# A change to a kernel

A Trainium2 kernel in raw Bass for eight cores. Each change is traced through the code before it is run; then its result is given, and at the end why.

## The inputs

From the reference program:

~~~python
kernel_name = 'mk_recurrent_d2_jaxref_r8_0ba7a1'
~~~

The reference program's inputs, by name, type and shape, before any split over the cores:

~~~text
L0_attn_x: float32 [4, 256, 512]
L0_attn_wq: float32 [512, 512]
L0_attn_wk: float32 [512, 512]
L0_attn_wv: float32 [512, 512]
L0_attn_wo: float32 [512, 512]
L0_ffn_gate_w: float32 [8, 512]
L0_ffn_gate_b: float32 [8]
L0_ffn_expert_w: float32 [8, 512, 512]
L0_ffn_expert_b: float32 [8, 512]
L1_attn_w_qkv: float32 [768, 512]
L1_attn_b_qkv: float32 [768]
L1_attn_w_dense: float32 [512, 512]
L1_attn_b_dense: float32 [512]
L1_ffn_router_w: float32 [4, 512]
L1_ffn_A: float32 [4, 16, 512]
L1_ffn_B: float32 [4, 512, 16]
~~~

## The kernel

This version passes the check below. Parts that the changes do not touch are left out, as marked.

~~~python
from collections import namedtuple
from contextlib import ExitStack
import numpy as np
import concourse.bass as bass
from concourse import mybir
from concourse.alu_op_type import AluOpType as ALU
F32 = mybir.dt.float32
F16 = mybir.dt.float16
BF16 = mybir.dt.bfloat16
U32 = mybir.dt.uint32
ACT = mybir.ActivationFunctionType
AX = mybir.AxisListType
CORES = 8
BATCH, SEQ, C = 4, 256, 512
P = 128
TILES = SEQ // P
CH = C // P
QT = (TILES, 1)
HEADS, HD = 32, 16
KV_HEADS = 8
GROUP = 4
PAIRS = GROUP // 2
GROUPS = HEADS // GROUP
BLK = 64
MAXROW = 3 * HD
FLAG = MAXROW + 2
BIG = 32768.0
VW = 2 * HD + 1
EXPERTS = 8
RANK, LORA = 16, 4
LORA_SCALE = 16.0 / RANK ** 0.5
EPS = 1e-5
NEG = -1e30
STEPS = 3 * CH
FIRST = 5
XS, WS = 16.0, 128.0
OUT = 1.0 / (XS * WS)
W_QKV0, W_QKV1 = 1536, 768
LATE = W_QKV0 // 512
ROUTER_AT = EXPERTS
A_AT = EXPERTS + LORA
W_SMALL = A_AT + LORA * RANK
SLOTS = 6
SLOT = 1024
ROPE0, COS1, SIN1, IOTA, SHUT, GATE_B, IDENT = 0, 6, 38, 70, 78, 79, 87
W_CONST = IDENT + P
B_EXP, B_O, B_Q, B_KV = 0, 32, 64, 96
Turn = namedtuple("Turn", "layer group n")
def build(nc, a):
    ctx = ExitStack()
    with ctx:
        def sb(name, shape, dt=F32):
            return ctx.enter_context(nc.sbuf_tensor(name, shape, dt))
        def ps(name, shape, dt=F32):
            return ctx.enter_context(nc.psum_tensor(name, shape, dt))
        w_qkv0 = sb("w_qkv0", [P, 2, CH, W_QKV0], F16)
# ... lines 57 to 62 left out
        bias = sb("bias", [P, 2, 512], F16)
        slots = sb("slots", [P, SLOTS, SLOT])
        const = sb("const", [P, W_CONST])
# ... lines 66 to 71 left out
        ones = sb("ones", [P, P], F16)
# ... lines 73 to 76 left out
        xn = sb("xn", [P, TILES, C])
# ... lines 78 to 81 left out
        mv = sb("mv", [P, TILES, 2])
        var_eps = sb("var_eps", [P, TILES])
        rstd = sb("rstd", [P, TILES])
        xT = sb("xT", [P, 2, CH, SEQ], F16)
# ... lines 86 to 91 left out
        kT = [sb(f"kT{i}", [P, PAIRS, 2, SEQ], F16) for i in range(2)]
        kT1 = w_exp[:, :, :, 0:512].rearrange("p a c (r n) -> p (a c) r n", r=2)
        qT1 = w_exp[:, :, :, 512:1024].rearrange("p a c (j n) -> p (a c) j n", j=PAIRS)[:, :, :, 0:P]
        qmT = sb("qmT", [P, PAIRS, SEQ], F16)
        p32 = sb("p32", [P, 4 * 512])
        rot, cosx = p32, p32[:, W_QKV1:2 * W_QKV1]
        p_hi = [sb(f"p_hi{i}", [P, 3 * 512], F16) for i in range(2)]
        p_lo = sb("p_lo", [P, 3 * 512], F16)
        recip = sb("recip", [P, TILES, GROUP])
        attn = [sb(f"attn{l}", [P, QT[l], P]) for l in range(2)]
        logits = [sb(f"logits{l}", [P, QT[l], 8]) for l in range(2)]
        top = [sb(f"top{l}", [P, QT[l], 8]) for l in range(2)]
        top_at = [sb(f"top_at{l}", [P, QT[l], 8], U32) for l in range(2)]
        top_f = [sb(f"top_f{l}", [P, QT[l], 2]) for l in range(2)]
# ... lines 106 to 117 left out
        psBW = ps("psBW", [P, 4, 512])
        psB, psW = psBW[:, 0:3, :], psBW[:, 3, :]
        psS = ps("psS", [P, 2, 512])
        psT = ps("psT", [P, 512])
        psO = ps("psO", [P, 512])
        tT = psT[:, :].bitcast(F16)
        o_ps = psO[:, 0:TILES * GROUP * (HD + 1)].rearrange("p (t h v) -> p t h v", t=TILES, h=GROUP)
        both = """x_in xn bn mv var rstd xt_ps xt_hi xt_lo proj small rope v_hi v_lo qk_hi qk_again qk_lo cleared logits top top_at top_f
            attn at_ps at_hi at_lo out th gated weighed"""
        one = """const x_out w_hi w_lo ones made masks rot cosx swap flags
            mid_raw chosen chosen_T chosenT ffn_bias ffn_in expert mixed resid
            t1 q_t k_t s_ps s_max t2 qm_t st p32 p_hi p_lo p_lo_rest pv recip
            r_bias r_exp r_first r_sel r_eg r_sum r_rec r_gate mid mid_hi mid_lo mid_ps midT delta v_ps final
            queries1 keys1 q_in k_in off_diag"""
        names = one.split() + [n + l for n in both.split() for l in "01"] + [f"staged{i}" for i in range(SLOTS)]
        s = {n: ctx.enter_context(nc.semaphore("s_" + n)) for n in names}
        block = ctx.enter_context(nc.Block())
        pieces, until = [], {}
        def expert_at(e):
            return (w_exp, 512 * e) if e < EXPERTS - LATE else (w_qkv0, 512 * (e - EXPERTS + LATE))
        def weight(name, dst, src, at, width):
            step = SLOT // width
            for c in range(0, CH, step):
                pieces.append((dst[:, :, c:c + step, at:at + width], src[:, c:c + step, :]))
            until[name] = len(pieces)
        def small_weight(name, dst, src):
            pieces.append((dst, src))
            until[name] = len(pieces)
        for part in range(3):
# ... lines 147 to 157 left out
        N = len(pieces)
        def piece(i):
            dst, src = pieces[i]
            slot = slots[:, i % SLOTS, :]
            if len(dst.shape) == 4:
                c, w = dst.shape[2:]
                return dst, slot[:, 0:c * w].rearrange("p (c w) -> p c w", c=c)
            return dst, slot[:, 0:dst.shape[2]]
        def staged(i):
            return s[f"staged{i % SLOTS}"], 16 * (i // SLOTS + 1)
        split_by = [until["exp1"] + k for k in range(2 * GROUPS + 1)]
        class Pieces:
            count = 0
            def until(self, up_to):
                lo, self.count = self.count, max(self.count, up_to)
                return range(lo, self.count)
        def heads(x, lo, hi):
            return x[:, lo:hi].rearrange("p (h d) -> p h d", d=HD)
        def stacks(l, t, part):
            if part == 1:
                return ks0[:, t] if l == 0 else ks1[:, t]
            return qs[0][:, t] if l == 0 else qs[1][:, 0, part // 2 * HEADS // 2:(part // 2 + 1) * HEADS // 2]
        def stacked(l, part, lo, hi):
            src = heads(rot, lo, hi)
            return src.unsqueeze(2).broadcast_to([P, KV_HEADS, 2, HD]) if l == 1 and part == 1 else src
        def turns(l):
            return [Turn(l, g, GROUPS * l + g) for g in range(GROUPS)]
        PROJ1 = {(1, 0): (0, 0, 256), (1, 1): (1, 512, 640), (0, 1): (2, 640, 768), (1, 2): (3, 256, 512)}
        def number0(t, part):
            return TILES * part + t
        def done(l, t):
            return t + 1 if l == 0 else TILES - t
        def maxima_before(n):
            return 3 * min(n, GROUPS) + 2 * max(n - GROUPS, 0)
        def score_banks(l):
            return 3 if l == 0 else 2
        EXPERT_ORDER = [(e, u) for e in range(6) for u in (1, 0)] + [(6, 1), (7, 1), (6, 0), (7, 0)]
        E = [("expert", *x) for x in EXPERT_ORDER]
        W = [("weights", i) for i in range(N + 1)]
        start = [("norm0", 0), ("norm0", 1), ("turn", 0, 0), ("turn", 0, 1), ("keep_warm", 6), W[2], W[5], ("flags",), ("proj", 0, 0, 0), ("small", 0), ("choose", 0), W[6],
                 ("proj", 0, 1, 0), ("stack", 0, 0, 0), W[7], ("proj", 0, 0, 1), ("stack", 0, 1, 0), W[8], ("proj", 0, 1, 1),
                 ("stack", 0, 0, 1), W[9], ("proj", 0, 0, 2), ("stack", 0, 1, 1), ("proj", 0, 1, 2)]
        lead = [("chosen",), W[10], ("bias", 0), ("bias", 1)]
        beside0 = [[[W[until["exp1"]], E[0]], [E[1], E[2]], []]] + [[[E[2 * k + 1]], [E[2 * k + 2]], []] for k in range(1, 6)] + [[[E[13]], [], []], [[E[14]], [], []]] + [
                   [[], [E[15]], [("gate", 1)]], [[], [], [W[until["q1"]], ("out0", 1)]], [[], [], [("gate", 0)]]]
        between = [("out0_rest", 1), ("out0", 0), ("out0_rest", 0), ("keep_warm", 5), ("weigh", 1), ("resid", 1), ("var", 1), ("weigh", 0), ("norm1", 1), ("resid", 0), ("var", 0),
                   ("turn", 1, 1), ("keep_warm", 6), ("norm1", 0), ("high", until["o1"]), W[until["o1"] - 1], ("proj", 1, 1, 0), ("turn", 1, 0), ("stack", 1, 1, 0), ("proj", 1, 1, 1), ("high", N),
# ... lines 205 to 209 left out
        OFF_PE = ("high", "norm0", "flags", "norm1", "weigh", "var", "gate", "gates", "add", "weights", "stack", "resid", "choose")
        def on_pe(x):
            return x[0] not in OFF_PE
        def out0_bank(t):
            return (3, 4)[t]
        def banked(jobs, order):
            out, i = [], 0
            for x in jobs:
                if x[0] in ("out0", "out0_rest"):
                    out.append((out0_bank(x[1]), *x))
                    continue
                out.append((order[i % len(order)], *x))
                i += on_pe(x)
            return out
        def placed(these, jobs):
            out = []
            for x, (first, second, third) in zip(these, jobs):
                nxt = 2 - x.group % 2 if x.layer == 0 else 1
                rest = banked(second + third, (nxt, 0))
                out.append([banked(first, (0,)), rest[:len(second)], rest[len(second):]])
            return out + [[[], banked(second, (0,)), banked(third, (1, 2))] for _, second, third in jobs[len(these):]]
        def program(job, run0, run1):
            for x in banked(start, (0, 1, 6, 2, 3, 4, 5, 6, 0, 1)):
                job(*x)
            run0(turns(0), beside0)
            for x in banked(between, (0, 5, 0, 6, 0, 1, 2, 5, 6, 0, 5)):
                job(*x)
            run1(turns(1))
            for x in end:
                job(*x)
        def in_flight(these, jobs):
            def turn(k):
                return these[k] if 0 <= k < len(these) else None
            return turn, len(these) + 3, placed(these, jobs), banked(lead, (0, 3, 4, 5))
        K_AT = PAIRS * SEQ
        def turned_queries(l):
            w = P * QT[l]
            return tT[:, 0:PAIRS * w].rearrange("p (j n) -> p j n", j=PAIRS)
        def turned_chunk(l):
            return psT[:, K_AT // 2:K_AT // 2 + P * QT[l]]
        def queries(x, pair):
            return qT[x.group % 2][:, pair, :] if x.layer == 0 else qT1[:, x.group, pair, :]
        def keys(x, pair):
            return kT[x.group % 2][:, pair, :, :] if x.layer == 0 else kT1[:, x.group, :, :]
        def scores_place(x):
            at = 0 if x.layer == 0 else 2 * (x.group % 2)
            return psBW[:, at:at + score_banks(x.layer), :]
        def exact_place(x):
            at, w = (0, 3 * 512) if x.layer == 0 else (2 * 512 * (x.group % 2), 2 * 512)
            return p32[:, at:at + w]
        def high_place(x):
            if x.layer == 1 and x.group % 3 == 2:
                return kT[1][:].rearrange("p j r n -> p (j r n)")
            return p_hi[x.group % (2, 3)[x.layer]][:, 0:512 * score_banks(x.layer)]
        def last_in_high_place(x):
            return x.n - 1 if x.layer == 0 or x.group < 2 else x.n - 2
        def low_place(x):
            if x.layer == 0 or x.group % 2 == 0:
                return p_lo[:, 0:512 * score_banks(x.layer)]
            return kT[0][:].rearrange("p j r n -> p (j r n)")
        SHARED = (GROUPS - 2, GROUPS - 1, TILES * GROUPS - 1)
        def low_share(x):
            w = 512 * score_banks(x.layer)
            return w if x.n not in SHARED else w // 2
        def last_in_place(x):
            return x.n if x.layer == 0 else max(GROUPS, x.n - 1)
        def chunked(x):
            return x is not None and x.group % 2 == 1
        @block.sync
        def _(sp):
            for t in range(TILES):
                sp.dma_start(x0[:, t, :], a["x"][:, t, :]).then_inc(s[f"x_in{t}"], 16)
            sp.dma_start(const[:], a["const"]).then_inc(s["const"], 16)
            for i in range(N):
                if i >= SLOTS:
                    sp.wait_ge(s["w_lo"], i - SLOTS + 1)
                sp.dma_start(piece(i)[1], pieces[i][1]).then_inc(staged(i)[0], 16)
            sp.wait_ge(s["final"], 1)
            sp.dma_start(a["out"], result).then_inc(s["x_out"], 16)
            sp.wait_ge(s["x_out"], 16)
        @block.gpsimd
        def _(pool):
            pool.memset(minus_half[:], -0.5).then_inc(s["masks"], 1)
            pool.memset(mask_qk[:], 0.0).then_inc(s["masks"], 1)
            pool.memset(mask_kq[:], 0.0).then_inc(s["masks"], 1)
            pool.wait_ge(s["masks"], 3)
            pool.affine_select(out=mask_qk[:], in_=mask_qk[:], compare_op=ALU.is_ge, fill=NEG, base=0,
                               pattern=[[-1, P]], channel_multiplier=1).then_inc(s["masks"], 1)
            pool.affine_select(out=mask_kq[:], in_=mask_kq[:], compare_op=ALU.is_ge, fill=NEG, base=0,
                               pattern=[[1, P]], channel_multiplier=-1).then_inc(s["masks"], 1)
            def clear(l):
                for t in range(TILES):
                    pool.memset(ks[l][:, t, :, MAXROW:FLAG], 1.0)
                    last = pool.memset(ks[l][:, t, :, FLAG + 1:BLK], 0.0)
                for t in range(QT[l]):
                    pool.memset(qs[l][:, t, :, MAXROW:FLAG], 0.0)
                    last = pool.memset(qs[l][:, t, :, FLAG + 1:BLK], 0.0)
                last.then_inc(s[f"cleared{l}"], 1)
            def clear_keys():
                pool.wait_ge(s["expert"], TILES)
                pool.memset(w_exp[:, :, :, 0:512].bitcast(F32), 0.0).then_inc(s["off_diag"], 1)
            clear(0)
            def rms(l, lo, hi, count):
                pool.wait_ge(s[f"var{l}"], count)
                pool.tensor_tensor(rstd[:, lo:hi], var_eps[:, lo:hi], minus_half[:, lo:hi], ALU.pow).then_inc(s[f"rstd{l}"], 1)
            def job(_, kind, *at):
                if kind == "var":
                    t, = at
                    rms(1, t, t + 1, done(1, t))
                elif kind == "stack":
                    l, t, part = at
                    if l == 0:
                        m = number0(t, part)
                        lo, hi = 512 * m, 512 * (m + 1)
                    else:
                        m, lo, hi = PROJ1[t, part]
                    pool.wait_ge(s[f"qk_hi{l}"], m + 1)
                    dst, src, low = stacks(l, t, part), stacked(l, part, lo, hi), (2 if part == 1 else 1) * HD
                    pool.tensor_tensor(dst[..., low:low + HD], src, dst[..., 0:HD], ALU.subtract).then_inc(s[f"qk_lo{l}"], 1)
            def low_parts(x):
                w = low_share(x)
                pool.wait_ge(s["p32"], x.n + 1)
                if x.n:
                    pool.wait_ge(s["pv"], last_in_place(x))
                pool.tensor_tensor(low_place(x)[:, 0:w], exact_place(x)[:, 0:w], high_place(x)[:, 0:w],
                                   ALU.subtract).then_inc(s["p_lo"], 1)
            def run0(these, jobs):
                turn, count, jobs, ahead = in_flight(these, jobs)
                for k in range(count):
                    if turn(k - 1) is not None:
                        low_parts(turn(k - 1))
                    for x in sum(jobs[k], []) if k < len(jobs) else []:
                        job(*x)
                    if k == 2:
                        clear_keys()
            def run1(these):
                for x in these:
                    low_parts(x)
# ... lines 348 to 352 left out
        def _(act):
            so_far = Pieces()
            def split(up_to):
                for i in so_far.until(up_to):
                    act.wait_ge(*staged(i))
                    if i == until[f"exp{EXPERTS - LATE - 1}"]:
                        act.wait_ge(s["v_ps"], TILES)
                    dst, src = piece(i)
                    act.activation(dst[:, 0], src, ACT.Copy, scale=WS).then_inc(s["w_hi"], 1)
            def job(bank, kind, *at):
                ps = bank_of[bank]
                half = ps.bitcast(F16)
                if kind in ("weights", "high"):
                    split(*at)
                elif kind == "turn":
                    l, t = at
                    act.wait_ge(s[f"xt_ps{l}"], done(l, t))
                    act.activation(xT[:, 0, :, t * P:(t + 1) * P], ps.rearrange("p (c n) -> p c n", c=CH),
                                   ACT.Copy, scale=XS).then_inc(s[f"xt_hi{l}"], 1)
                elif kind == "proj":
                    l, t, part = at
                    if l == 0 and part < 2:
                        m = number0(t, part)
                        act.wait_ge(s["proj0"], m + 1)
                        act.wait_ge(s["const"], 16)
                        src2 = ps.rearrange("p (n two) -> p n two", two=2)
                        dst2 = rot[:, 512 * m:512 * (m + 1)].rearrange("p (n two) -> p n two", two=2)
                        act.activation(dst2[:, :, 0], src2[:, :, 1], ACT.Copy, scale=rope0[:, t, 1:2])
                        act.activation(dst2[:, :, 1], src2[:, :, 0], ACT.Copy, scale=rope0[:, t, 2:3]).then_inc(s["rot"], 1)
                    elif l == 0:
                        act.wait_ge(s["v_ps"], t + 1)
                        act.activation(vs[0][:, t, :, 0:HD], heads(ps, 0, 512), ACT.Copy, scale=OUT).then_inc(s["v_hi0"], 1)
                    elif part == 1:
                        act.wait_ge(s["proj1"], PROJ1[t, part][0] + 1)
                        act.activation(vs[1][:, t, :, 0:HD], heads(ps, 128, 256), ACT.Copy, scale=OUT).then_inc(s["v_hi1"], 1)
                elif kind == "stack":
                    l, t, part = at
# ... lines 390 to 394 left out
                    dst = stacks(l, t, part)
                    act.wait_ge(s[f"rope{l}"], m + 1)
                    act.activation(dst[..., 0:HD], stacked(l, part, lo, hi), ACT.Copy).then_inc(s[f"qk_hi{l}"], 1)
                    j = 1 if part == 1 else 2
                    act.activation(dst[..., j * HD:(j + 1) * HD], stacked(l, part, lo, hi), ACT.Copy).then_inc(s[f"qk_again{l}"], 1)
                elif kind == "chosen":
                    act.wait_ge(s["chosen_T"], 1)
# ... lines 402 to 428 left out
            def turned(x):
                act.wait_ge(s["t1"], x.n + 1)
                act.activation(qT[x.group % 2][:], turned_queries(x.layer), ACT.Copy).then_inc(s["q_t"], 1)
            def with_maxima(x):
                act.wait_ge(s["t2"], x.n + 1)
                act.activation(qmT[:, :, 0:P * QT[x.layer]], turned_queries(x.layer), ACT.Copy).then_inc(s["qm_t"], 1)
# ... lines 435 to 449 left out
            def chunk_hi(x):
                l, c = x.layer, x.group // 2
                act.wait_ge(s[f"at_ps{l}"], c + 1)
                act.activation(aT[l][:, 0, c, :], turned_chunk(l), ACT.Copy, scale=XS).then_inc(s[f"at_hi{l}"], 1)
            def run0(these, jobs):
                turn, count, jobs, ahead = in_flight(these, jobs)
                turned(these[0])
                for x in ahead:
                    job(*x)
                for k in range(count):
                    mine = jobs[k] if k < len(jobs) else [[], [], []]
                    if turn(k - 1) is not None:
                        softmax(turn(k - 1), 0)
                    if turn(k) is not None and turn(k + 1) is not None:
                        turned(turn(k + 1))
                    if turn(k - 1) is not None:
                        softmax(turn(k - 1), 1)
                    for x in mine[0]:
                        job(*x)
                    if k < GROUPS:
                        split(split_by[2 * k + 1])
                    if turn(k) is not None:
                        with_maxima(turn(k))
                    if chunked(turn(k - 3)):
                        chunk_hi(turn(k - 3))
                    for x in mine[1]:
                        job(*x)
                    if k < GROUPS:
                        split(split_by[2 * k + 2])
                    for x in mine[2]:
                        job(*x)
            def run1(these):
# ... lines 482 to 494 left out
                chunk_hi(these[GROUPS - 1])
            act.wait_ge(s["masks"], 1)
            act.activation(r_bias[:], minus_half[:, 0:1], ACT.Exp)
            program(job, run0, run1)
        @block.vector
        def _(dve):
            def wait_alone(name, value):
                dve.wait_ge(s["const"], 16)
                dve.wait_ge(s[name], value)
            so_far = Pieces()
            def split(up_to):
                for i in so_far.until(up_to):
                    dst, src = piece(i)
                    dve.wait_ge(s["w_hi"], i + 1)
                    dve.scalar_tensor_tensor(out=dst[:, 1], in0=src, scalar=WS, in1=dst[:, 0],
                                             op0=ALU.mult, op1=ALU.subtract).then_inc(s["w_lo"], 1)
            def norm_stats(l, t):
                dve.bn_stats(stats[:, t, :], x0[:, t, :]).then_inc(s[f"bn{l}"], 1)
            def norm_var(l, lo, hi, count):
                dve.wait_ge(s[f"bn{l}"], count)
                for t in range(lo, hi):
                    dve.bn_aggr(mv[:, t, :], stats[:, t, :]).then_inc(s[f"mv{l}"], 1)
                dve.wait_ge(s[f"mv{l}"], count)
                dve.tensor_scalar(var_eps[:, lo:hi], mv[:, lo:hi, 1], EPS, None, ALU.add).then_inc(s[f"var{l}"], 1)
            def norm_x(l, t):
                dve.wait_ge(s[f"rstd{l}"], done(l, t))
                dve.tensor_scalar(xn[:, t, :], x0[:, t, :], mv[:, t, 0:1], rstd[:, t:t + 1],
                                  ALU.subtract, ALU.mult).then_inc(s[f"xn{l}"], 1)
            def largest(l):
                wait_alone(f"logits{l}", QT[l])
                for t in range(QT[l]):
                    dve.max(top[l][:, t, :], logits[l][:, t, :]).then_inc(s[f"top{l}"], 1)
                wait_alone(f"top{l}", QT[l])
                for t in range(QT[l]):
                    dve.max_index(top_at[l][:, t, :], top[l][:, t, :], logits[l][:, t, :]).then_inc(s[f"top_at{l}"], 1)
                dve.wait_ge(s[f"top_at{l}"], QT[l])
                dve.tensor_copy(top_f[l][:], top_at[l][:, :, 0:2]).then_inc(s[f"top_f{l}"], 1)
            def gate_logits(ps):
                dve.wait_ge(s["small0"], 1)
                for t in range(TILES):
                    dve.scalar_tensor_tensor(out=logits[0][:, t, :], in0=ps[:, EXPERTS * t:EXPERTS * (t + 1)], scalar=OUT,
                                             in1=gate_bias, op0=ALU.mult, op1=ALU.add).then_inc(s["logits0"], 1)
            def choose():
                largest(0)
                dve.wait_ge(s["top_f0"], 1)
                for t in range(TILES):
                    dve.tensor_scalar(chosen[:, t, :], iota8, top_f[0][:, t, 0:1], None, ALU.is_equal)
                    last = dve.tensor_scalar(chosen16[:, t, :], iota8, top_f[0][:, t, 0:1], None, ALU.is_equal)
                last.then_inc(s["chosen"], 1)
            def router_logits(ps):
                dve.wait_ge(s["small1"], 1)
                dve.tensor_scalar(logits[1][:, 0, 0:LORA], ps[:, 0:LORA], OUT, None, ALU.mult).then_inc(s["logits1"], 1)
                dve.tensor_copy(mid[:], ps[:, LORA:LORA + LORA * RANK]).then_inc(s["mid_raw"], 1)
            def route():
                largest(1)
                dve.tensor_scalar(r_bias[:], top[1][:, :, 0], -1.0, None, ALU.mult).then_inc(s["r_bias"], 1)
                dve.wait_ge(s["top_f1"], 1)
                dve.tensor_scalar(r_sel[:], iota8[:, 0:LORA], top_f[1][:, 0, 0:1], None, ALU.is_equal).then_inc(s["r_first"], 1)
                dve.wait_ge(s["r_first"], 1)
                dve.scalar_tensor_tensor(out=r_sel[:], in0=iota8[:, 0:LORA], scalar=top_f[1][:, 0, 1:2], in1=r_sel[:],
                                         op0=ALU.is_equal, op1=ALU.add).then_inc(s["r_sel"], 1)
            def gates():
# ... lines 557 to 573 left out
                dve.tensor_tensor(mid16[:, 1, :], mid[:], mid16[:, 0, :], ALU.subtract).then_inc(s["mid_lo"], 1)
            def flags():
                for l in range(2):
                    n_k = (HEADS, 2 * KV_HEADS)[l]
                    dve.tensor_copy(ks[l][:, 0, :, FLAG], shut.broadcast_to([P, n_k]))
                    dve.memset(ks[l][:, 1, :, FLAG], 0.0)
                    if l == 0:
                        dve.memset(qs[l][:, 0, :, FLAG], 0.0)
                    last_ = dve.memset(qs[l][:, QT[l] - 1, :, FLAG], BIG)
                last_.then_inc(s["flags"], 1)
            def job(bank, kind, *at):
                ps = bank_of[bank]
# ... lines 586 to 593 left out
                    norm_var(1, t, t + 1, done(1, t))
                elif kind == "norm1":
                    norm_x(1, *at)
                elif kind == "turn":
                    l, t = at
                    tok = slice(t * P, (t + 1) * P)
                    dve.wait_ge(s[f"xt_hi{l}"], done(l, t))
                    dve.scalar_tensor_tensor(out=xT[:, 1, :, tok], in0=ps.rearrange("p (c n) -> p c n", c=CH), scalar=XS,
                                             in1=xT[:, 0, :, tok], op0=ALU.mult, op1=ALU.subtract).then_inc(s[f"xt_lo{l}"], 1)
                elif kind == "small":
                    (gate_logits, router_logits)[at[0]](ps)
                elif kind == "choose":
                    (choose, route)[at[0]]()
                elif kind == "gates":
                    gates()
                elif kind == "proj":
                    l, t, part = at
                    if l == 0 and part < 2:
                        m = number0(t, part)
                        dst = rot[:, 512 * m:512 * (m + 1)]
                        dve.wait_ge(s["rot"], number0(t, part) + 1)
                        dve.scalar_tensor_tensor(out=dst, in0=ps, scalar=rope0[:, t, 0:1], in1=dst,
                                                 op0=ALU.mult, op1=ALU.add).then_inc(s["rope0"], 1)
                    if l == 1:
                        n_h, half = KV_HEADS if part == 1 else HEADS // 2, HD // 2
# ... lines 619 to 624 left out
                        for lo in (0, half):
                            hi = half - lo
                            last_ = dve.tensor_tensor(dst[:, :, lo:lo + half], heads(ps, 0, w)[:, :, hi:hi + half],
                                                      sin1[:, t, lo:lo + half].unsqueeze(1).broadcast_to([P, n_h, half]), ALU.mult)
                        last_.then_inc(s["swap"], 1)
                        dve.tensor_tensor(heads(cosx, at_lo, at_hi), heads(ps, 0, w),
                                          cos1[:, t, :].unsqueeze(1).broadcast_to([P, n_h, HD]), ALU.mult).then_inc(s["cosx"], 1)
# ... lines 632 to 689 left out
            def k_turned(x):
                dve.wait_ge(s["q_t"], x.n + 1)
                dst, src = kT[x.group % 2], tT[:, K_AT:K_AT + PAIRS * SEQ].rearrange("p (j n) -> p j n", j=PAIRS)
                dve.tensor_copy(dst[0:BLK, :, 0, :], src[0:BLK])
                dve.tensor_copy(dst[BLK:P, :, 1, :], src[BLK:P]).then_inc(s["k_t"], 1)
            def maxima(x):
                at, first, q = maxima_before(x.n), GROUP * x.group, qs[x.layer]
                for j in range(score_banks(x.layer)):
                    dve.wait_ge(s["s_ps"], at + j + 1)
                    if x.layer == 0 and j == 0:
                        out, src = q[:, 0, first:first + GROUP, MAXROW], psS[:, at % 2, :].rearrange("p (h k) -> p h k", h=GROUP)
                    else:
                        pair = j - (x.layer == 0)
                        out = q[:, QT[x.layer] - 1, first + PAIRS * pair:first + PAIRS * (pair + 1), MAXROW]
                        src = psS[:, (at + j) % 2, :].rearrange("p (h k) -> p h k", h=PAIRS)
                    dve.tensor_reduce(out, src, AX.X, ALU.max, negate=True).then_inc(s["s_max"], 1)
# ... lines 706 to 719 left out
            def low_rest(x):
                lo, hi = low_share(x), 512 * score_banks(x.layer)
                dve.wait_ge(s["p32"], x.n + 1)
                dve.wait_ge(s["pv"], last_in_place(x))
                dve.tensor_tensor(low_place(x)[:, lo:hi], exact_place(x)[:, lo:hi], high_place(x)[:, lo:hi],
                                  ALU.subtract).then_inc(s["p_lo_rest"], 1)
            def chunk_lo(x):
                l, c = x.layer, x.group // 2
                dve.wait_ge(s[f"at_hi{l}"], c + 1)
                dve.scalar_tensor_tensor(out=aT[l][:, 1, c, :], in0=turned_chunk(l), scalar=XS, in1=aT[l][:, 0, c, :],
                                         op0=ALU.mult, op1=ALU.subtract).then_inc(s[f"at_lo{l}"], 1)
            def run0(these, jobs):
                turn, count, jobs, ahead = in_flight(these, jobs)
                k_turned(these[0])
                for x in ahead:
                    job(*x)
                for k in range(count):
                    mine = jobs[k] if k < len(jobs) else [[], [], []]
                    if turn(k) is not None:
                        maxima(turn(k))
                        if turn(k + 1) is not None:
                            k_turned(turn(k + 1))
                    for x in mine[0]:
                        job(*x)
                    if k == GROUPS - 1:
                        low_rest(turn(k - 1))
                    if k < GROUPS:
                        split(split_by[2 * k + 1])
                    if turn(k - 2) is not None:
                        outputs(turn(k - 2))
                    if k == GROUPS:
                        low_rest(turn(k - 1))
                    if chunked(turn(k - 3)):
                        chunk_lo(turn(k - 3))
                    for x in mine[1]:
                        job(*x)
                    if k < GROUPS:
                        split(split_by[2 * k + 2])
                    for x in mine[2]:
                        job(*x)
# ... lines 760 to 783 left out
            dve.memset(logits[1][:, :, LORA:8], NEG)
            dve.memset(ones[:], XS).then_inc(s["ones"], 1)
            for t in range(TILES):
                dve.wait_ge(s[f"x_in{t}"], 16)
                norm_stats(0, t)
                norm_var(0, t, t + 1, t + 1)
            dve.wait_ge(s["const"], 16)
            dve.tensor_copy(ident16[:], ident32)
            dve.tensor_copy(identb[:], ident32).then_inc(s["made"], 1)
            program(job, run0, run1)
        @block.tensor
        def _(pe):
            def keep_warm(out, n):
                for _ in range(n):
                    pe.matmul(out, ones[:], ones[:].unsqueeze(1).broadcast_to([P, GROUP, P]), start=True, stop=True)
            pe.wait_ge(s["ones"], 1)
            keep_warm(psO[:], 12)
            pe.wait_ge(s["made"], 1)
            pe.wait_ge(s["masks"], 5)
            def product(out, lhs, t, w, lo, start=True, part=(0, STEPS)):
                at = slice(t * P, (t + 1) * P)
                steps = [(c, i, j) for c in range(CH) for i, j in ((0, 0), (0, 1), (1, 0))]
                for c, i, j in steps[slice(*part)]:
                    last_ = pe.matmul(out, lhs[:, i, c, at], w[:, j, c, lo:lo + out.shape[1]], start=start and (c, i, j) == steps[0],
                                      stop=(c, i, j) == steps[-1])
                return last_
            def add_row(out, row, at=0):
                for j in range(2):
                    pe.matmul(out, ones[row:row + 1, :], bias[row:row + 1, j, at:at + out.shape[1]], start=j == 0, stop=False)
            def turn_q(x):
                q, g, w = qs[x.layer], x.group, QT[x.layer]
                for j in range(PAIRS):
                    for t in range(w):
                        h = GROUP * g + 2 * j
                        at = (j * w + t) * P
                        last = pe.transpose(tT[:, at:at + P], q[:, t, h:h + 2, :].rearrange("p h k -> p (h k)"), ident16[:])
                return last
            def turn_qk(x):
                g, n = x.group, x.n
                if g == 0:
                    pe.wait_ge(s["qk_lo0"], 2 * TILES)
                    pe.wait_ge(s["qk_again0"], 2 * TILES)
                    pe.wait_ge(s["cleared0"], 1)
                    pe.wait_ge(s["flags"], 1)
                if n > 1:
                    pe.wait_ge(s["qm_t"], n - 1)
# ... lines 830 to 920 left out
            def turn_chunk(x):
                l, g, _ = x
                if g > 1:
                    pe.wait_ge(s[f"at_lo{l}"], g // 2)
                pe.wait_ge(s[f"attn{l}"], g + 1)
                for t in range(QT[l]):
                    last_ = pe.transpose(turned_chunk(l)[:, t * P:(t + 1) * P], attn[l][:, t, :], ident32)
                last_.then_inc(s[f"at_ps{l}"], 1)
# ... lines 929 to 946 left out
            def free(bank):
                if bank in held:
                    pe.wait_ge(*held.pop(bank))
            def job(bank, kind, *at, lo=0, hi=STEPS):
# ... lines 951 to 958 left out
                if kind == "turn":
                    l, t = at
                    pe.wait_ge(s[f"xn{l}"], done(l, t))
                    for c in range(CH):
                        last_ = pe.transpose(ps[:, c * P:(c + 1) * P], xn[:, t, c * P:(c + 1) * P], ident32)
                    last_.then_inc(s[f"xt_ps{l}"], 1)
                elif kind == "small":
                    l, = at
                    pe.wait_ge(s["w_lo"], until["small"])
                    pe.wait_ge(s[f"xt_lo{l}"], TILES)
                    for i in range(QT[l]):
                        width = EXPERTS if l == 0 else W_SMALL - ROUTER_AT
                        last_ = product(ps[:, width * i:width * (i + 1)], xT, i + TILES - QT[l], w_small, (0, ROUTER_AT)[l])
                    last_.then_inc(s[f"small{l}"], 1)
                elif kind == "proj":
                    l, t, part = at
                    if l == 0:
                        if lo == 0:
                            pe.wait_ge(s["w_lo"], until[f"qkv0_{part}"])
                        last_ = product(ps, xT, t, w_qkv0, 512 * part, part=(lo, hi))
                        if hi == STEPS:
                            last_.then_inc(s["v_ps"] if part == 2 else s["proj0"], 1)
                    else:
                        w, row, b_at, w_at = (256, B_KV, 0, 512) if part == 1 else (256, B_Q, 128 * part, 128 * part)
                        pe.wait_ge(s["w_lo"], until["kv1" if part == 1 else "q1"])
                        pe.wait_ge(s["xt_lo1"], done(1, t))
                        add_row(ps[:, 0:w], row, b_at)
                        product(ps[:, 0:w], xT, t, w_qkv1, w_at, start=False).then_inc(s["proj1"], 1)
                elif kind == "chosen":
                    pe.wait_ge(s["chosen"], 1)
                    for t in range(TILES):
                        last_ = pe.transpose(half[0:EXPERTS, t * P:(t + 1) * P], chosen16[:, t, :], ident16[:])
                    last_.then_inc(s["chosen_T"], 1)
                elif kind == "bias":
                    t, = at
                    pe.wait_ge(s["w_lo"], until["bias"])
                    pe.wait_ge(s["chosenT"], 1)
                    for j in range(2):
                        last_ = pe.matmul(ps, chosenT[:, t * P:(t + 1) * P], bias[0:EXPERTS, j, :], start=j == 0, stop=j == 1)
                    last_.then_inc(s["ffn_bias"], 1)
                elif kind == "expert":
                    e, t = at
                    if lo == 0:
                        pe.wait_ge(s["w_lo"], until[f"exp{e}"])
                    last_ = product(ps, xT, t, *expert_at(e), part=(lo, hi))
                    if hi == STEPS:
                        last_.then_inc(s["expert"], 1)
                elif kind == "out0":
                    t, = at
                    pe.wait_ge(s["w_lo"], until["o0"])
                    pe.wait_ge(s["at_lo0"], CH - 1)
                    pe.wait_ge(s["p32"], GROUPS)
                    product(ps, aT[0], t, w_o0, 0, part=(0, STEPS - 3))
                elif kind == "out0_rest":
                    t, = at
                    pe.wait_ge(s["at_lo0"], CH)
                    product(ps, aT[0], t, w_o0, 0, part=(STEPS - 3, STEPS)).then_inc(s["out0"], 1)
                elif kind == "keep_warm":
                    keep_warm(ps, *at)
                elif kind == "queries":
# ... lines 1019 to 1022 left out
                    for j in range(HEADS // 4):
                        h = HEADS // 2 * hf + 2 * j
                        last_ = pe.transpose(half[:, j * P:(j + 1) * P], qs[1][:, 0, h:h + 2, :].rearrange("p h k -> p (h k)"), ident16[:])
                    last_.then_inc(s["queries1"], 1)
                elif kind == "keys":
                    hf, = at
                    pe.wait_ge(s["qk_lo1"], PROJ1[0, 1][0] + 1)
                    pe.wait_ge(s["qk_again1"], PROJ1[0, 1][0] + 1)
                    for h in range(KV_HEADS // 2):
                        for t in range(TILES):
                            last_ = pe.transpose(half[:, h * SEQ + t * P:h * SEQ + (t + 1) * P],
                                                 ks1[:, t, KV_HEADS // 2 * hf + h].rearrange("p r k -> p (r k)"), ident16[:])
                    last_.then_inc(s["keys1"], 1)
                elif kind == "mid":
                    pe.wait_ge(s["mid_lo"], 1)
                    pe.wait_ge(s["p32"], TILES * GROUPS - 1)
                    pe.transpose(half[:, 0:P], mid16[:].rearrange("p a n -> p (a n)"), ident16[:]).then_inc(s["mid_ps"], 1)
                elif kind == "delta":
                    pe.wait_ge(s["w_lo"], N)
                    pe.wait_ge(s["s_max"], maxima_before(TILES * GROUPS))
                    pe.wait_ge(s["midT"], 1)
                    for j in range(2):
                        last_ = pe.matmul(ps, midT[0:(P, P // 2)[j], :], w_b[0:(P, P // 2)[j], j, :], start=j == 0, stop=j == 1)
                    last_.then_inc(s["delta"], 1)
                elif kind == "out1":
                    pe.wait_ge(s["at_lo1"], hi // 3)
                    last_ = product(ps, aT[1], 0, w_o1, 0, start=False, part=(lo, hi))
                    if hi == STEPS:
                        last_.then_inc(s["out1"], 1)
            def large(x):
                return x[0] == "expert"
            def run0(these, jobs):
                turn, count, jobs, ahead = in_flight(these, jobs)
                turn_qk(these[0])
                for x in ahead:
                    job(*x)
                for k in range(count):
                    mine = jobs[k] if k < len(jobs) else [[], [], []]
                    mine = [[x for x in y if on_pe(x[1:])] for y in mine]
                    cut = [x for x in mine[0][:1] if large(x[1:])] if turn(k) is not None else []
                    busy = bool(mine[1])
                    def between():
                        if turn(k + 1) is not None:
                            x = turn(k - 4)
                            if chunked(x):
                                pe.wait_ge(s[f"at_lo{x.layer}"], x.group // 2 + 1)
                            turn_qk(turn(k + 1))
                        for x in cut:
                            job(*x, hi=FIRST)
                    if turn(k) is not None:
                        scores(turn(k), between)
                        for x in cut:
                            job(*x, lo=FIRST)
                        for x in mine[0][len(cut):]:
                            job(*x)
                    drain = mine[1] if turn(k) is None else []
                    for x in drain:
                        job(*x, hi=FIRST)
                    if turn(k - 2) is not None and (busy or turn(k) is None):
                        values(turn(k - 2))
                    if turn(k) is not None:
                        pe.wait_ge(s["s_max"], maxima_before(turn(k).n + 1))
                        if turn(k + 1) is not None:
                            pe.wait_ge(s["k_t"], turn(k).n + 2)
                    if chunked(turn(k - 3)):
                        turn_chunk(turn(k - 3))
                    for x in drain:
                        job(*x, lo=FIRST)
                    if turn(k) is not None:
                        turn_q(turn(k)).then_inc(s["t2"], 1)
                        for x in mine[1]:
                            job(*x)
                        if not busy and turn(k - 2) is not None:
                            values(turn(k - 2))
                        scores_t(turn(k))
                    for x in mine[2]:
                        job(*x)
# ... lines 1100 to 1134 left out
            def out1_bias(bank, _):
                pe.wait_ge(s["s_max"], maxima_before(TILES * GROUPS))
                add_row(bank_of[bank], B_O)
            def job_or_rest(bank, kind, *at):
                job(bank, kind, *at, lo=STEPS - 3 if kind == "out1" else 0)
            program(job_or_rest, run0, run1)
def kernel(**inputs):
# ... lines 1142 to 1146 left out
    def chunks(w):
        return w.T.reshape(CH, P, -1).transpose(1, 0, 2)
    bias = np.zeros((P, 512), np.float32)
    bias[B_EXP:B_EXP + EXPERTS] = v["L0_ffn_expert_b"]
    bias[B_O] = v["L1_attn_b_dense"]
    bias[B_Q] = v["L1_attn_b_qkv"][order][:512]
# ... lines 1153 to 1168 left out
    for core in range(CORES):
# ... lines 1170 to 1177 left out
        tables += [np.tile(np.arange(8), (P, 1)), np.full((P, 1), 0.0 if half else -BIG), np.tile(v["L0_ffn_gate_b"], (P, 1)), np.eye(P)]
# ... lines 1179 to 1182 left out
    aps = {name[3:]: nc.dram_tensor(name, x.shape, mybir.dt.from_np(x.dtype), kind="ExternalInput").ap() for name, x in in_maps[0].items()}
    aps["out"] = nc.dram_tensor("out", (P, C), F32, kind="ExternalOutput").ap()
# ... lines 1185 to 1188 left out
~~~

## The check

Each version is built for the chip and then run in the instruction-level simulator with its race detector on. The run must end, and the outputs must be finite and agree with the reference within bounds. A version can fail by a data race, a semaphore race, a deadlock, NaN or inf, wrong values, a read of memory that it has not written, or a refusal by the build. The simulator fills memory that was never written with NaN and refuses most reads of bytes that still belong to an earlier tile.

## Change 1, to the kernel above

~~~diff
--- before.py
+++ after.py
@@ -33,6 +33,7 @@
 NEG = -1e30
 STEPS = 3 * CH
 FIRST = 5
+WHOLE = 2
 XS, WS = 16.0, 128.0
 OUT = 1.0 / (XS * WS)
 W_QKV0, W_QKV1 = 1536, 768
@@ -95,7 +96,9 @@
         qmT = sb("qmT", [P, PAIRS, SEQ], F16)
         p32 = sb("p32", [P, 4 * 512])
         rot, cosx = p32, p32[:, W_QKV1:2 * W_QKV1]
-        p_hi = [sb(f"p_hi{i}", [P, 3 * 512], F16) for i in range(2)]
+        p_his = sb("p_his", [P, 2, 3 * 512], F16)
+        p_hi = [p_his[:, i, :] for i in range(2)]
+        x32T = p_his[:].rearrange("p i n -> p (i n)").bitcast(F32)[:, 0:CH * SEQ].rearrange("p (c n) -> p c n", c=CH)
         p_lo = sb("p_lo", [P, 3 * 512], F16)
         recip = sb("recip", [P, TILES, GROUP])
         attn = [sb(f"attn{l}", [P, QT[l], P]) for l in range(2)]
@@ -122,7 +125,7 @@
         psO = ps("psO", [P, 512])
         tT = psT[:, :].bitcast(F16)
         o_ps = psO[:, 0:TILES * GROUP * (HD + 1)].rearrange("p (t h v) -> p t h v", t=TILES, h=GROUP)
-        both = """x_in xn bn mv var rstd xt_ps xt_hi xt_lo proj small rope v_hi v_lo qk_hi qk_again qk_lo cleared logits top top_at top_f
+        both = """x_in x_32 xn bn mv var rstd xt_ps xt_hi xt_lo proj small rope v_hi v_lo qk_hi qk_again qk_lo cleared logits top top_at top_f
             attn at_ps at_hi at_lo out th gated weighed"""
         one = """const x_out w_hi w_lo ones made masks rot cosx swap flags
             mid_raw chosen chosen_T chosenT ffn_bias ffn_in expert mixed resid
@@ -163,11 +166,13 @@
                 c, w = dst.shape[2:]
                 return dst, slot[:, 0:c * w].rearrange("p (c w) -> p c w", c=c)
             return dst, slot[:, 0:dst.shape[2]]
+        def halves(n):
+            return n - WHOLE
         def staged(i):
             return s[f"staged{i % SLOTS}"], 16 * (i // SLOTS + 1)
         split_by = [until["exp1"] + k for k in range(2 * GROUPS + 1)]
         class Pieces:
-            count = 0
+            count = WHOLE
             def until(self, up_to):
                 lo, self.count = self.count, max(self.count, up_to)
                 return range(lo, self.count)
@@ -194,8 +199,8 @@
         EXPERT_ORDER = [(e, u) for e in range(6) for u in (1, 0)] + [(6, 1), (7, 1), (6, 0), (7, 0)]
         E = [("expert", *x) for x in EXPERT_ORDER]
         W = [("weights", i) for i in range(N + 1)]
-        start = [("norm0", 0), ("norm0", 1), ("turn", 0, 0), ("turn", 0, 1), ("keep_warm", 6), W[2], W[5], ("flags",), ("proj", 0, 0, 0), ("small", 0), ("choose", 0), W[6],
-                 ("proj", 0, 1, 0), ("stack", 0, 0, 0), W[7], ("proj", 0, 0, 1), ("stack", 0, 1, 0), W[8], ("proj", 0, 1, 1),
+        start = [("norm0", 0), ("norm0", 1), ("turn", 0, 0), ("turn", 0, 1), ("keep_warm", 3), ("flags",), W[4], ("proj", 0, 0, 0), W[5], ("proj", 0, 1, 0),
+                 ("stack", 0, 0, 0), W[6], ("small", 0), ("choose", 0), ("stack", 0, 1, 0), W[7], ("proj", 0, 0, 1), W[8], ("proj", 0, 1, 1),
                  ("stack", 0, 0, 1), W[9], ("proj", 0, 0, 2), ("stack", 0, 1, 1), ("proj", 0, 1, 2)]
         lead = [("chosen",), W[10], ("bias", 0), ("bias", 1)]
         beside0 = [[[W[until["exp1"]], E[0]], [E[1], E[2]], []]] + [[[E[2 * k + 1]], [E[2 * k + 2]], []] for k in range(1, 6)] + [[[E[13]], [], []], [[E[14]], [], []]] + [
@@ -229,7 +234,7 @@
                 out.append([banked(first, (0,)), rest[:len(second)], rest[len(second):]])
             return out + [[[], banked(second, (0,)), banked(third, (1, 2))] for _, second, third in jobs[len(these):]]
         def program(job, run0, run1):
-            for x in banked(start, (0, 1, 6, 2, 3, 4, 5, 6, 0, 1)):
+            for x in banked(start, (0, 1, 6, 2, 4, 3, 5, 6, 0, 1)):
                 job(*x)
             run0(turns(0), beside0)
             for x in banked(between, (0, 5, 0, 6, 0, 1, 2, 5, 6, 0, 5)):
@@ -281,8 +286,10 @@
                 sp.dma_start(x0[:, t, :], a["x"][:, t, :]).then_inc(s[f"x_in{t}"], 16)
             sp.dma_start(const[:], a["const"]).then_inc(s["const"], 16)
             for i in range(N):
-                if i >= SLOTS:
-                    sp.wait_ge(s["w_lo"], i - SLOTS + 1)
+                if SLOTS <= i < SLOTS + WHOLE:
+                    sp.wait_ge(s["proj0"], TILES)
+                elif i >= SLOTS:
+                    sp.wait_ge(s["w_lo"], halves(i - SLOTS + 1))
                 sp.dma_start(piece(i)[1], pieces[i][1]).then_inc(staged(i)[0], 16)
             sp.wait_ge(s["final"], 1)
             sp.dma_start(a["out"], result).then_inc(s["x_out"], 16)
@@ -505,7 +512,7 @@
             def split(up_to):
                 for i in so_far.until(up_to):
                     dst, src = piece(i)
-                    dve.wait_ge(s["w_hi"], i + 1)
+                    dve.wait_ge(s["w_hi"], halves(i + 1))
                     dve.scalar_tensor_tensor(out=dst[:, 1], in0=src, scalar=WS, in1=dst[:, 0],
                                              op0=ALU.mult, op1=ALU.subtract).then_inc(s["w_lo"], 1)
             def norm_stats(l, t):
@@ -597,6 +604,10 @@
                 elif kind == "turn":
                     l, t = at
                     tok = slice(t * P, (t + 1) * P)
+                    if l == 0:
+                        dve.wait_ge(s["xt_ps0"], t + 1)
+                        dve.tensor_scalar(x32T[:, :, tok], ps.rearrange("p (c n) -> p c n", c=CH), XS * WS, None,
+                                          ALU.mult).then_inc(s["x_320"], 1)
                     dve.wait_ge(s[f"xt_hi{l}"], done(l, t))
                     dve.scalar_tensor_tensor(out=xT[:, 1, :, tok], in0=ps.rearrange("p (c n) -> p c n", c=CH), scalar=XS,
                                              in1=xT[:, 0, :, tok], op0=ALU.mult, op1=ALU.subtract).then_inc(s[f"xt_lo{l}"], 1)
@@ -807,6 +818,14 @@
                     last_ = pe.matmul(out, lhs[:, i, c, at], w[:, j, c, lo:lo + out.shape[1]], start=start and (c, i, j) == steps[0],
                                       stop=(c, i, j) == steps[-1])
                 return last_
+            def whole_product(out, t):
+                pe.wait_ge(s[f"x_320"], t + 1)
+                at = slice(t * P, (t + 1) * P)
+                for c in range(CH):
+                    if c % 2 == 0:
+                        pe.wait_ge(*staged(c // 2))
+                    last_ = pe.matmul(out, x32T[:, c, at], piece(c // 2)[1][:, c % 2, :], start=c == 0, stop=c == CH - 1)
+                return last_
             def add_row(out, row, at=0):
                 for j in range(2):
                     pe.matmul(out, ones[row:row + 1, :], bias[row:row + 1, j, at:at + out.shape[1]], start=j == 0, stop=False)
@@ -964,7 +983,7 @@
                     last_.then_inc(s[f"xt_ps{l}"], 1)
                 elif kind == "small":
                     l, = at
-                    pe.wait_ge(s["w_lo"], until["small"])
+                    pe.wait_ge(s["w_lo"], halves(until["small"]))
                     pe.wait_ge(s[f"xt_lo{l}"], TILES)
                     for i in range(QT[l]):
                         width = EXPERTS if l == 0 else W_SMALL - ROUTER_AT
@@ -973,14 +992,16 @@
                 elif kind == "proj":
                     l, t, part = at
                     if l == 0:
-                        if lo == 0:
-                            pe.wait_ge(s["w_lo"], until[f"qkv0_{part}"])
-                        last_ = product(ps, xT, t, w_qkv0, 512 * part, part=(lo, hi))
+                        if part:
+                            pe.wait_ge(s["w_lo"], halves(until[f"qkv0_{part}"]))
+                            last_ = product(ps, xT, t, w_qkv0, 512 * part, part=(lo, hi))
+                        else:
+                            last_ = whole_product(ps, t)
                         if hi == STEPS:
                             last_.then_inc(s["v_ps"] if part == 2 else s["proj0"], 1)
                     else:
                         w, row, b_at, w_at = (256, B_KV, 0, 512) if part == 1 else (256, B_Q, 128 * part, 128 * part)
-                        pe.wait_ge(s["w_lo"], until["kv1" if part == 1 else "q1"])
+                        pe.wait_ge(s["w_lo"], halves(until["kv1" if part == 1 else "q1"]))
                         pe.wait_ge(s["xt_lo1"], done(1, t))
                         add_row(ps[:, 0:w], row, b_at)
                         product(ps[:, 0:w], xT, t, w_qkv1, w_at, start=False).then_inc(s["proj1"], 1)
@@ -991,7 +1012,7 @@
                     last_.then_inc(s["chosen_T"], 1)
                 elif kind == "bias":
                     t, = at
-                    pe.wait_ge(s["w_lo"], until["bias"])
+                    pe.wait_ge(s["w_lo"], halves(until["bias"]))
                     pe.wait_ge(s["chosenT"], 1)
                     for j in range(2):
                         last_ = pe.matmul(ps, chosenT[:, t * P:(t + 1) * P], bias[0:EXPERTS, j, :], start=j == 0, stop=j == 1)
@@ -999,13 +1020,13 @@
                 elif kind == "expert":
                     e, t = at
                     if lo == 0:
-                        pe.wait_ge(s["w_lo"], until[f"exp{e}"])
+                        pe.wait_ge(s["w_lo"], halves(until[f"exp{e}"]))
                     last_ = product(ps, xT, t, *expert_at(e), part=(lo, hi))
                     if hi == STEPS:
                         last_.then_inc(s["expert"], 1)
                 elif kind == "out0":
                     t, = at
-                    pe.wait_ge(s["w_lo"], until["o0"])
+                    pe.wait_ge(s["w_lo"], halves(until["o0"]))
                     pe.wait_ge(s["at_lo0"], CH - 1)
                     pe.wait_ge(s["p32"], GROUPS)
                     product(ps, aT[0], t, w_o0, 0, part=(0, STEPS - 3))
@@ -1038,7 +1059,7 @@
                     pe.wait_ge(s["p32"], TILES * GROUPS - 1)
                     pe.transpose(half[:, 0:P], mid16[:].rearrange("p a n -> p (a n)"), ident16[:]).then_inc(s["mid_ps"], 1)
                 elif kind == "delta":
-                    pe.wait_ge(s["w_lo"], N)
+                    pe.wait_ge(s["w_lo"], halves(N))
                     pe.wait_ge(s["s_max"], maxima_before(TILES * GROUPS))
                     pe.wait_ge(s["midT"], 1)
                     for j in range(2):
~~~

### Trace

**Step 1. Hunks in order.**
- `WHOLE = 2`: a new constant for two pieces.
- `p_his` [P, 2, 1536] F16 replaces two `p_hi` tensors. `p_hi[i]` are views, and `x32T` is an F32 view [P, 4, 256] of the same bytes.
- `both` gains `x_32`, so the names `x_320` and `x_321`.
- `halves(n) = n - WHOLE`; `Pieces.count` starts at 2.
- `start` is reordered: W[2] is gone, both part-0 projections come first, `small` comes later. The bank order becomes (0,1,6,2,4,3,...).
- SP: pieces 6 and 7 wait `proj0` ≥ 2; later ones wait `w_lo` ≥ i-7.
- DVE `split`: `w_hi` ≥ i-1.
- DVE `turn`: for l = 0, a new `tensor_scalar` reads `ps` into `x32T` and increments `x_320`.
- PE: `whole_product`; part 0 uses it. The printed `w_lo` waits pass through `halves`.

**Step 2. Do the views fit?** `p_his` is 2·1536·2 = 6144 bytes per partition, the same total as before. `x32T` takes 4·256·4 = 4096 bytes: all 3072 of `p_hi[0]` and 1024 of `p_hi[1]`. Reading 3072 F16 as 1536 F32 and slicing 1024 is consistent. `high_place` slices `p_hi[..][:, 0:...]`, which a view also accepts. There is no space growth, and 123 semaphores stay under the 256 on the core, of which some are reserved.

**Step 3. Can softmax overwrite `x32T` too early?** ACT writes `p_hi` in `run0`, after the `start` jobs. In `start` it runs `act.wait_ge(s["proj0"], m + 1)`; for (t=1, part 0), m = 1, so it waits for 2. That increment sits on the last matmul of the second `whole_product`, and the TensorE page has matmuls finish in program order. ACT then queues its `p_hi` writes behind that wait. DVE's write of `x32T` precedes through `x_320`. These are ordered.

**Step 4. Piece counting.** ACT's first split is i = 2 and leaves `w_hi` = 1. DVE at i = 2 waits `halves(3)` = 1, which matches. Piece 10 gives `w_hi` = 9 = `halves(11)`. The final N gives N-2, which `delta` waits for as `halves(N)`. Every printed `w_lo` wait is shifted; whether a left-out line holds another cannot be seen.

**Step 5. Slot reuse.** Pieces 0 and 1 sit in slots 0 and 1 and are now read only by PE. Piece 6 (slot 0) waits `proj0` ≥ `TILES` = 2, so both products have finished reading. Piece 8 (slot 2) waits `w_lo` ≥ `halves(3)` = 1, which is piece 2 split by DVE, itself behind ACT's read. Piece 12 (slot 0) waits `halves(7)` = 5, pieces 2 to 6. PE's waits on `staged0` ≥ 16 and `staged1` ≥ 16 precede the second DMA on each semaphore, because SP issues it only after `proj0` = 2. No different increment can meet those waits.

**Step 6. Does the new `start` order deadlock?** PE: turns, keep_warm, proj000, proj010, small, proj001. Proj000 needs `x_320` ≥ 1 and staged pieces 0 and 1, none of which depends on splitting. DVE reaches W[4] after the turns and splits pieces 2 and 3, already DMA'd in slots 2 and 3. Then rope for t=0 waits `rot`, which follows `proj0`. W[5] takes piece 4, W[6] piece 5. W[7] needs piece 6, released by `proj0` = 2, already issued earlier on PE. In the earlier order `small` followed W[5] on DVE and preceded W[6], so its piece count cannot exceed 5 for that order to run; now it follows W[6], so DVE has already split it. No cycle shows.

**Step 7. Banks.** The PE jobs in `start` get: turn 0→0, turn 1→1, keep_warm→6, proj000→2, proj010→4, small→3, proj001→5, proj011→6, proj002→0, proj012→1. Each job keeps the bank it had. The `held` table is in left-out lines.

**Step 8. `whole_product` operands and values.** `piece(c // 2)[1]` is [P, 2, 512] F32, indexed `[:, c % 2, :]` to [P, 512]; lhsT is [P, 128] F32; output 512 fp32 columns is one bank. `start=c == 0` and `stop=c == 3` make a clean group. The scale is 16·128 times x against raw w, the same 2048 that the split product carried, so `rope0` still fits. Part 0 of `w_qkv0` is no longer written early, but proj part 0 no longer reads it, and expert 5 writes it before its own read.

**Step 9. Who else reads the turn's bank when the new DVE instruction does?** DVE runs `dve.wait_ge(s["xt_ps0"], t + 1)` and then `dve.tensor_scalar(x32T[:, :, tok], ps.rearrange(...), XS * WS, ...)`. ACT's `turn` runs `act.wait_ge(s[f"xt_ps{l}"], done(l, t))` with `done(0, t)` = t+1, then `act.activation(xT[:, 0, ...], ps.rearrange(...))`.

For t = 0 both wait for `xt_ps0` ≥ 1 and both read all 512 columns of bank 0 on all 128 partitions. For t = 1 both wait for 2 and read bank 1. Is there an edge between them? DVE's `dve.wait_ge(s[f"xt_hi{l}"], done(l, t))` comes after the new instruction, not before it. ACT waits on nothing that DVE's `tensor_scalar` increments; `x_320` is waited for by PE alone. So nothing orders the two reads, and one increment releases both.

The bytes are only read, so is this harmless? The Trainium skill's PSUM page says that two engines on one bank × quadrant at once raise `PSUM_COLLISION`, ScalarE read with VectorE read included, with readers getting wrong data. The old `turn` had DVE wait for `xt_hi`, which kept ACT and DVE apart. Similarly `k_turned` waits `q_t` before reading another part of the same `psT` bank that ACT reads. The new read has lost that protection.

**Step 10. Could timing keep them apart?** ACT and DVE have no other work queued between these points that forces a gap. ACT has only its early `r_bias` activation. DVE finishes `norm0` before PE can transpose, so it too stands at the wait. Overlap is the expected schedule for t = 0. For t = 1 DVE may lag behind its `xt_lo` work, but no semaphore requires it.

**Step 11. Weighing.** Views, counts, slots, order and scale all close. The open fault is the unordered ACT and DVE read of banks 0 and 1 in the layer-0 `turn`, met at the first tile. What remains uncertain is whether the detector counts two reads of one bank as a conflict; the page cited says that the hardware does. The forecast is a PSUM bank conflict at the first turn.

Verdict before the run: it fails with a data race (chance of passing: 30 in 100).

### Result

The version failed with a data race.

~~~text
PsumBankConflict: PSUM bank conflict (core 0): Activation READ(psBW) and the earlier DVE READ(psBW) both use PSUM bank 3, partitions 0-31, and nothing orders them: the earlier instruction is DVE instruction #19 and engine Activation is only synchronized with DVE instructions through #17.
Prior Instruction I-540 : DVE TensorScalarPtr wait:S[s_xt_ps0]>=1 out=[dt.float32@p_his_set:[[1536, 128], [256, 4], [1, 128]]] in=[dt.float32@psBW_set+1536:[[2048, 128], [1, 512]], 2048] op0=AluOpType.mult reverse0=False op1=AluOpType.bypass reverse1=False apply_transpose=False is_tensor_scalar_addr=False is_scalar_tensor_tensor=False is_tensor_tensor_scan=False negate_second_output=False  update:S[s_x_320]++1
Current Instruction I-220 : ACT Activation wait:S[s_xt_ps0]>=1 out=[dt.float16@xT_set:[[2048, 128], [256, 4], [1, 128]]] in=[dt.float32@psBW_set+1536:[[2048, 128], [1, 512]], 0, 16, 0] func=ActivationFunctionType.Copy  update:S[s_xt_hi0]++1
~~~

## Trying a fix

Step 9 found it: I-540 is the new DVE `tensor_scalar`, I-220 ACT's `xt_hi0` copy; both wait `s_xt_ps0` ≥ 1 and read `psBW` bank 3 (offset 1536). DVE must wait `xt_hi` before both its reads; the second tile has the same fault, mended by the same line.

~~~diff
--- before.py
+++ after.py
@@ -605,9 +605,8 @@
                     l, t = at
                     tok = slice(t * P, (t + 1) * P)
+                    dve.wait_ge(s[f"xt_hi{l}"], done(l, t))
                     if l == 0:
-                        dve.wait_ge(s["xt_ps0"], t + 1)
                         dve.tensor_scalar(x32T[:, :, tok], ps.rearrange("p (c n) -> p c n", c=CH), XS * WS, None,
                                           ALU.mult).then_inc(s["x_320"], 1)
-                    dve.wait_ge(s[f"xt_hi{l}"], done(l, t))
                     dve.scalar_tensor_tensor(out=xT[:, 1, :, tok], in0=ps.rearrange("p (c n) -> p c n", c=CH), scalar=XS,
                                              in1=xT[:, 0, :, tok], op0=ALU.mult, op1=ALU.subtract).then_inc(s[f"xt_lo{l}"], 1)
~~~

ACT's copy now completes before either DVE read of the bank. `xt_hi0` depends only on `xt_ps0`, so no cycle arises, and every count stays as it was. The new read still precedes the `xt_lo0` increment on DVE, so a later bank release tied to that increment likely covers it. The remaining risk is a second fault hidden behind the first, in the reordered `start`, the left-out `held` entries or a left-out `w_lo` wait. Chance of passing: 85 in 100.

The patched version passed the check.

The pass confirms that both layer-0 tiles' reads are now ordered; the patched version was not run on a chip. The patch cures the fault with the one edge that was missing. It gives up only the chance for DVE's new read to start before ACT's copy ends, and keeps the rest of the change. The forecast's later bank release rests on left-out lines; the run met no conflict there. No other printed place shows the slip.

## Why change 1 failed

The rule, from the PSUM page and the message: two engines may not use one bank × quadrant at once, two reads included, unless something orders them. The original kernel was protected because DVE's only read in `turn` followed its `xt_hi` wait.

On a chip an overlap would do harm: the page measured ScalarE read against VectorE read raising `PSUM_COLLISION`, with readers mostly getting wrong data. This kernel on a chip: not run.

The trace in hindsight. Step 9 decided it. Its "bank 0" is the job's bank number; the message gives PSUM bank 3.

Step 10 is false in "DVE finishes `norm0` before PE can transpose": PE's tile-0 turn waits for `xn0` ≥ `done(0, 0)` = 1, and `norm_x` increments once per tile, so the second `norm0` may still be running. The gap between #17 and #19 likely holds it.

The counts 123, 6144, 4096 and the piece waits recount correctly. The result settles step 11's doubt: the detector does report two reads of one bank. Step 7 left `held`, and step 4 any unseen `w_lo` wait, to left-out lines; the patched version's pass shows no fault from either.

To carry over. When a change adds an access to a PSUM tile, check that semaphores order it against every other engine's access to the same bank and quadrant, reads included; a shared wait on the producer orders neither reader against the other.
